# A change to a kernel

A Trainium2 kernel in Tile for eight cores. Each change is traced through the code before it is run; then its result is given, and at the end why.

## The inputs

From the reference program:

~~~python
kernel_name = 'mk_conv_seq_d2_conv_nchw512_r2_19dfc5'
~~~

The reference program's inputs, by name, type and shape, before any split over the cores:

~~~text
x: bfloat16 [16, 256, 32, 32]
L0_conv_gn_w: bfloat16 [256]
L0_conv_gn_b: bfloat16 [256]
L0_conv_qkv_w: bfloat16 [768, 256]
L0_conv_qkv_b: bfloat16 [768]
L0_conv_proj_w: bfloat16 [256, 256]
L0_conv_proj_b: bfloat16 [256]
L1_conv_router_w: bfloat16 [8, 256]
L1_conv_router_b: bfloat16 [8]
L1_conv_w1: bfloat16 [8, 64, 256, 1, 1]
L1_conv_w2: bfloat16 [8, 64, 64, 3, 3]
L1_conv_w3: bfloat16 [8, 256, 64, 1, 1]
L1_conv_g1: bfloat16 [64]
L1_conv_b1: bfloat16 [64]
L1_conv_m1: bfloat16 [64]
L1_conv_v1: bfloat16 [64]
L1_conv_g2: bfloat16 [64]
L1_conv_b2: bfloat16 [64]
L1_conv_m2: bfloat16 [64]
L1_conv_v2: bfloat16 [64]
L1_conv_g3: bfloat16 [256]
L1_conv_b3: bfloat16 [256]
L1_conv_m3: bfloat16 [256]
L1_conv_v3: bfloat16 [256]
~~~

## The kernel

This version passes the check below.

~~~python
import numpy as np
from concourse import mybir, bass
from concourse.libnrt import (PhysicalAddress, get_dma_mask_from_physical,
                              logical_to_physical_core_id)
DT = mybir.dt.bfloat16
F32 = mybir.dt.float32
ALU = mybir.AluOpType
ACT = mybir.ActivationFunctionType
ET = mybir.EngineType
def input_shard_spec():
    return {"x": (("core_a", "core_b", "hbm"), None, None, None)}
def phys_of(logical, node):
    return PhysicalAddress.from_phys(
        logical_to_physical_core_id(logical, node, trn_type="TRN2"), node_id=node)
class Kern:
    def __init__(self, tc, ins, outs):
        self.tc, self.nc, self.ins, self.out = tc, tc.nc, ins, outs[0]
    def evac(self, eng, out, in_, bias=None, relu=False, accum=None):
        nc = self.nc
        if eng == "a":
            func = ACT.Relu if relu else (ACT.Identity if bias is not None else ACT.Copy)
            kw = {}
            if bias is not None:
                kw["bias"] = bias
            if accum is not None:
                kw["accum_out"] = accum
            nc.scalar.activation(out, in_, func, **kw)
        else:
            if bias is None:
                nc.vector.tensor_copy(out, in_)
            elif relu:
                nc.vector.tensor_scalar(out, in_, bias, 0.0, ALU.add, ALU.max)
            elif accum is not None:
                nc.vector.tensor_scalar(out, in_, bias, None, ALU.add, ALU.add, accum_out=accum)
            else:
                nc.vector.tensor_scalar(out, in_, bias, None, ALU.add)
    def setup(self):
        nc, ins, cp, wp = self.nc, self.ins, self.const, self.work
        x = ins["x"]
        self.x = [cp.tile([128, 2, 1024], DT, name=f"x{i}") for i in range(2)]
        xq = [nc.sync, nc.scalar]
        for t in range(2):
            xq[t].dma_start(out=self.x[0][:, t], in_=x[0, t * 128:(t + 1) * 128].rearrange("p h w -> p (h w)"))
        eye = nc.inline_tensor(np.eye(128, dtype=np.float32), name="c_eye")
        d64 = (np.arange(128)[:, None] % 64 == np.arange(128)[None, :] % 64).astype(np.float32)
        bd = (np.arange(128)[:, None] // 8 == np.arange(128)[None, :] // 8).astype(np.float32) / 8.0
        d64t = nc.inline_tensor(d64, name="c_d64")
        bdt = nc.inline_tensor(bd, name="c_bd")
        self.ident = cp.tile([128, 128], DT, name="ident")
        self.d64 = cp.tile([128, 128], DT, name="d64")
        self.bd = cp.tile([128, 128], F32, name="bd")
        va = cp.tile([16, 128], DT, name="va")
        vb = cp.tile([64, 128], DT, name="vb")
        qw = cp.tile([128, 6, 256], DT, name="qw")
        warm = cp.tile([128, 512], DT, name="warm")
        nc.vector.memset(warm[:], 0.0)
        nc.gpsimd.dma_start(self.ident[:], eye[:])
        nc.sync.dma_start(out=qw[:], in_=ins["L0_conv_qkv_w"].rearrange("(k p) c -> p k c", p=128))
        nc.sync.dma_start(out=self.bd[:], in_=bdt[:])
        nc.sync.dma_start(out=va[0:2], in_=ins["L0_conv_gn_w"].rearrange("(k c) -> k c", c=128))
        nc.sync.dma_start(out=va[2:4], in_=ins["L0_conv_gn_b"].rearrange("(k c) -> k c", c=128))
        nc.sync.dma_start(out=va[4:10], in_=ins["L0_conv_qkv_b"].rearrange("(k c) -> k c", c=128))
        nc.sync.dma_start(out=va[10:12], in_=ins["L0_conv_proj_b"].rearrange("(k c) -> k c", c=128))
        nc.sync.dma_start(out=self.x[1][:], in_=x[1].rearrange("(t p) h w -> p t (h w)", p=128))
        nc.gpsimd.dma_start(self.d64[:], d64t[:])
        self.pw = pw = cp.tile([128, 2, 256], DT, name="pw")
        nc.sync.dma_start(out=pw[:], in_=ins["L0_conv_proj_w"].rearrange("(k p) c -> p k c", p=128))
        r = 0
        for n in ("g3", "b3", "m3", "v3"):
            nc.sync.dma_start(out=vb[r:r + 2], in_=ins["L1_conv_" + n].rearrange("(k c) -> k c", c=128))
            r += 2
        for n in ("g1", "b1", "m1", "v1", "g2", "b2", "m2", "v2"):
            for h in range(2):
                nc.sync.dma_start(out=vb[r:r + 1, h * 64:(h + 1) * 64], in_=ins["L1_conv_" + n].rearrange("(k c) -> k c", k=1))
            r += 1
        for t in range(2):
            nc.sync.dma_start(out=vb[r:r + 8], in_=ins["L1_conv_router_w"][:, t * 128:(t + 1) * 128])
            r += 8
        nvb = r
        rb = cp.tile([1, 8], DT, name="rb")
        nc.sync.dma_start(out=rb[:], in_=ins["L1_conv_router_b"].rearrange("(k c) -> k c", k=1))
        w1r = cp.tile([128, 4, 256], DT, name="w1r")
        w2r = cp.tile([128, 4, 576], DT, name="w2r")
        w3r = cp.tile([128, 8, 2, 64], DT, name="w3r")
        for t in range(2):
            nc.sync.dma_start(out=w3r[:, :, t], in_=ins["L1_conv_w3"][:, t * 128:(t + 1) * 128].rearrange("e p i a b -> p e (i a b)"))
        nc.sync.dma_start(out=w1r[:], in_=ins["L1_conv_w1"].rearrange("(k e) o i a b -> (e o) k (i a b)", e=2))
        nc.sync.dma_start(out=w2r[:], in_=ins["L1_conv_w2"].rearrange("(k e) o i a b -> (e o) k (i a b)", e=2))
        self.onesf = cp.tile([128, 128], F32, name="onesf")
        nc.gpsimd.memset(self.onesf[:], 1.0)
        self.onesb = cp.tile([128, 1], DT, name="onesb")
        nc.gpsimd.memset(self.onesb[:], 1.0)
        self.mhalf = cp.tile([128, 8], F32, name="mhalf")
        nc.gpsimd.memset(self.mhalf[:], -0.5)
        self.v = {i: wp.tile([128, 8, 4, 65], DT, name="v", bufs=2) for i in range(2)}
        for i in range(2):
            nc.gpsimd.memset(self.v[i][:, :, :, 64:65], 1.0)
        def warmup(n, rhs):
            ps = self.psM.tile([128, 512], F32, name="M", tag="M")
            for _ in range(n):
                nc.tensor.matmul(ps[:], warm[:, 0:128], rhs, start=True, stop=True)
        warmup(11, warm[:])
        x0 = self.x[0]
        mv = self.mv[0]
        junk = wp.tile([128, 1024], DT, name="junk")
        nc.scalar.activation(junk[:], x0[:, 1], ACT.Copy, scale=1.0 / 1024, accum_out=mv[:, 1, 0:1])
        nc.scalar.activation(junk[:], x0[:, 1], ACT.Square, scale=1.0 / 32, accum_out=mv[:, 1, 1:2])
        self.gn_stats(0, (0,))
        wT_ps = [self.psS.tile([128, 1024], DT, name="S", tag="S") for _ in range(2)]
        self.wT = [cp.tile([128, 768], DT, name=f"wT{t}") for t in range(2)]
        for t in range(2):
            for k in range(6):
                nc.tensor.transpose(wT_ps[t][:, k * 128:(k + 1) * 128], qw[:, k, t * 128:(t + 1) * 128], self.ident[:])
            if t == 0:
                g = self.gn_groups(0)
        self.evac("a", self.wT[0][:], wT_ps[0][:, 0:768])
        va_ps = self.psM.tile([128, 16], DT, name="M", tag="M")
        nc.tensor.transpose(va_ps[:, 0:12], va[0:12], self.ident[0:12, 0:12])
        warmup(6, warm[:])
        rstd = self.gn_rstd(g)
        self.vA = cp.tile([128, 12], F32, name="vA")
        self.evac("v", self.vA[:], va_ps[:, 0:12])
        self.evac("a", self.wT[1][:], wT_ps[1][:, 0:768])
        self.gn_apply(0, g, rstd)
        self.late = (pw, vb, nvb, rb, w1r, w2r, w3r)
    def late_small(self):
        nc, cp = self.nc, self.const
        pw, vb, nvb, rb, w1r, w2r, w3r = self.late
        vps = self.psM.tile([128, 64], DT, name="M", tag="M")
        nc.tensor.transpose(vps[:, 0:nvb], vb[0:nvb], self.ident[0:nvb, 0:nvb])
        vB = cp.tile([128, 64], F32, name="vB")
        self.evac("v", vB[:, 0:nvb], vps[:, 0:nvb])
        self.rwT = vB[:, 16:32].rearrange("p (k e) -> p k e", k=2)
        self.rwb = cp.tile([128, 2, 8], DT, name="rwb")
        nc.gpsimd.tensor_copy(self.rwb[:], self.rwT)
        gv = cp.tile([128, 4, 4], F32, name="gv")
        for i in range(4):
            nc.gpsimd.tensor_copy(gv[:, i, 0:2], vB[:, 2 * i:2 * i + 2])
            nc.gpsimd.tensor_copy(gv[:, i, 2:3], vB[:, 8 + i:9 + i])
            nc.gpsimd.tensor_copy(gv[:, i, 3:4], vB[:, 12 + i:13 + i])
        sc = cp.tile([128, 4], F32, name="bnsc")
        self.bnt = cp.tile([128, 4], F32, name="bnt")
        nc.gpsimd.tensor_scalar(sc[:], gv[:, 3], 1.0, 1e-5, ALU.mult, ALU.add)
        nc.gpsimd.tensor_tensor(sc[:], sc[:], self.mhalf[:, 0:4], ALU.pow)
        nc.gpsimd.tensor_mul(sc[:], sc[:], gv[:, 0])
        nc.gpsimd.tensor_mul(self.bnt[:], sc[:], gv[:, 2])
        nc.gpsimd.tensor_sub(self.bnt[:], gv[:, 1], self.bnt[:])
        w3s = cp.tile([128, 2, 8, 64], DT, name="w3s")
        self.w3s = w3s
        for t in range(2):
            nc.gpsimd.tensor_scalar(w3s[:, t], w3r[:, :, t], sc[:, t:t + 1], 1.0, ALU.mult, ALU.mult)
        self.w1 = cp.tile([128, 4, 256], DT, name="w1")
        self.w2 = cp.tile([128, 4, 9, 64], DT, name="w2")
        nc.gpsimd.tensor_scalar(self.w1[:], w1r[:], sc[:, 2:3], 1.0, ALU.mult, ALU.mult)
        for k in range(4):
            nc.gpsimd.tensor_scalar(self.w2[:, k], w2r[:, k].rearrange("p (i t) -> p t i", t=9), sc[:, 3:4], 1.0,
                                    ALU.mult, ALU.mult)
        self.h1 = [cp.tile([128, 34 * 34 + 8], DT, name=f"h1_{i}") for i in range(2)]
        for i in range(2):
            nc.gpsimd.memset(self.h1[i][:], 0.0)
    def late_pT(self):
        nc, cp, pw = self.nc, self.const, self.pw
        pps = self.psM.tile([128, 2, 256], DT, name="M", tag="M")
        self.pT = cp.tile([128, 2, 256], DT, name="pT")
        for t in range(2):
            for k in range(2):
                nc.tensor.transpose(pps[:, t, k * 128:(k + 1) * 128], pw[:, k, t * 128:(t + 1) * 128], self.ident[:])
        self.evac("v", self.pT[:], pps[:])
    def late_router(self):
        nc, cp = self.nc, self.const
        rb = self.late[3]
        ps = self.psM.tile([128, 2, 8], F32, name="M", tag="M")
        for ct in range(2):
            for k in range(2):
                nc.tensor.matmul(ps[:, ct], self.pw[:, k, ct * 128:(ct + 1) * 128], self.rwb[:, k], start=(k == 0), stop=(k == 1))
        self.MT = cp.tile([128, 2, 8], F32, name="MT")
        nc.vector.tensor_scalar(self.MT[:], ps[:], 1.0 / 1024, None, ALU.mult)
        self.B0 = cp.tile([128, 8], F32, name="B0")
        nc.gpsimd.memset(self.B0[:], 0.0)
        nc.gpsimd.tensor_copy(self.B0[0:1], rb[:])
        vb1k = cp.tile([128, 2], F32, name="vb1k")
        nc.gpsimd.tensor_scalar(vb1k[:], self.vA[:, 8:10], 1024.0, 0.0, ALU.mult, ALU.add)
        for hp in range(2):
            nc.vector.scalar_tensor_tensor(self.B0[:], self.MT[:, hp], vb1k[:, hp:hp + 1], self.B0[:], ALU.mult, ALU.add)
    def base(self, img):
        nc, wp = self.nc, self.work
        mp = wp.tile([128, 2], F32, name="mp", bufs=2)
        nc.vector.tensor_tensor(mp[:], self.mv[img][:, :, 0], self.vA[:, 10:12], ALU.add)
        b = self.B0
        for k in range(2):
            self.bases[img] = wp.tile([128, 8], F32, name=f"base{k}", bufs=2)
            nc.vector.scalar_tensor_tensor(self.bases[img][:], self.rwT[:, k], mp[:, k:k + 1], b[:], ALU.mult, ALU.add)
            b = self.bases[img]
        self.pr[img] = b
    def late_w3T(self, ks):
        nc = self.nc
        for k in ks:
            ps = self.psM.tile([128, 2, 128], DT, name="M", tag="M")
            for t in range(2):
                nc.tensor.transpose(ps[:, t], self.w3s[:, t, 2 * k:2 * k + 2], self.ident[:])
            self.evac("v", self.w3T[:, k].rearrange("p (t o) -> p t o", t=2), ps[:])
    def gn_stats(self, img, ts, cs=(0, 1)):
        nc, wp, x, mv = self.nc, self.work, self.x[img], self.mv[img]
        for t in ts:
            if 0 in cs:
                self.st = wp.tile([128, 2, 6], F32, name="gnst", bufs=2)
            st = self.st
            for c in cs:
                nc.vector.bn_stats(st[:, c], x[:, t, c * 512:(c + 1) * 512])
            if 1 not in cs:
                continue
            ma = wp.tile([128, 2], F32, name="gnma", bufs=2)
            nc.vector.bn_aggr(ma[:], st[:])
            nc.vector.scalar_tensor_tensor(mv[:, t, 1:2], ma[:, 0:1], ma[:, 0:1], ma[:, 1:2], ALU.mult, ALU.add)
            nc.vector.tensor_copy(mv[:, t, 0:1], ma[:, 0:1])
    def gn_groups(self, img):
        gps = self.psM.tile([128, 2, 2], F32, name="M", tag="M")
        self.nc.tensor.matmul(gps[:], self.bd[:], self.mv[img][:], start=True, stop=True)
        return gps
    def gn_rstd(self, gps):
        nc, wp = self.nc, self.work
        g = wp.tile([128, 2, 2], F32, name="gng", bufs=2)
        nc.vector.tensor_copy(g[:], gps[:])
        m2 = wp.tile([128, 2], F32, name="gnm2", bufs=2)
        var = wp.tile([128, 2], F32, name="gnvar", bufs=2)
        nc.vector.tensor_tensor(m2[:], g[:, :, 0], g[:, :, 0], ALU.mult)
        nc.vector.scalar_tensor_tensor(var[:], g[:, :, 1], 1e-5, m2[:], ALU.add, ALU.subtract)
        nc.vector.tensor_scalar(var[:], var[:], 1e-5, None, ALU.max)
        nc.gpsimd.tensor_tensor(var[:], var[:], self.mhalf[:, 0:2], ALU.pow)
        return g, var
    def gn_apply(self, img, gps, rstd):
        nc, wp, x = self.nc, self.work, self.x[img]
        g, var = rstd
        scl = wp.tile([128, 2], F32, name="gnscl", bufs=2)
        sh = wp.tile([128, 2], F32, name="gnsh", bufs=2)
        nc.vector.tensor_mul(scl[:], var[:], self.vA[:, 0:2])
        nc.vector.scalar_tensor_tensor(sh[:], g[:, :, 0], -1.0, scl[:], ALU.mult, ALU.mult)
        nc.vector.tensor_add(sh[:], sh[:], self.vA[:, 2:4])
        self.xn[img] = xn = wp.tile([128, 2, 1024], DT, name="xn", bufs=2)
        for mh in range(2):
            for t in range(2):
                c = slice(mh * 512, mh * 512 + 512)
                nc.vector.tensor_scalar(xn[:, t, c], x[:, t, c], scl[:, t:t + 1], sh[:, t:t + 1], ALU.mult, ALU.add)
    def gn1(self):
        g = self.gn_groups(1)
        self.gn_apply(1, g, self.gn_rstd(g))
    def qk(self, img, oc, mh, eng="v"):
        nc, xn = self.nc, self.xn[img]
        dst = (self.q if oc < 2 else self.k)[img]
        ps = self.psM.tile([128, 512], F32, name="M", tag="M")
        for t in range(2):
            nc.tensor.matmul(ps[:], self.wT[t][:, oc * 128:(oc + 1) * 128], xn[:, t, mh * 512:(mh + 1) * 512],
                             start=(t == 0), stop=(t == 1))
        self.evac(eng, dst[:, oc % 2, mh * 512:(mh + 1) * 512], ps[:], bias=self.vA[:, 4 + oc:5 + oc])
    def vproj(self, img, j):
        nc, xn, v = self.nc, self.xn[img], self.v[img]
        ps = self.psM.tile([128, 2, 256], F32, name="M", tag="M")
        for i in range(2):
            for t in range(2):
                nc.tensor.matmul(ps[:, i], xn[:, t, (j + i) * 128:(j + i + 1) * 128], self.wT[t][:, 512:768],
                                 start=(t == 0), stop=(t == 1))
        self.evac("v", v[:, j:j + 2, :, 0:64], ps[:].rearrange("p j (h d) -> p j h d", h=4))
    def attn_S(self, img, hp, mh, j):
        nc = self.nc
        S = self.psS.tile([128, 2, 512], F32, name="S", tag="S")
        q, k = self.q[img], self.k[img]
        for h in range(2):
            r = slice(h * 64, h * 64 + 64)
            nc.tensor.matmul(S[:, h], k[r, hp, j * 128:(j + 1) * 128], q[r, hp, mh * 512:(mh + 1) * 512],
                             start=True, stop=True)
        P = self.pP.tile([128, 2, 512], DT, name="P")
        nc.scalar.activation(P[:], S[:], ACT.Exp, scale=0.125)
        return P
    def attn_AV(self, img, hp, mh, j, P):
        nc = self.nc
        if j == 0:
            self.av = self.psA.tile([128, 2, 512], F32, name="A", tag="A")
        v = self.v[img]
        for h in range(2):
            for mt in range(4):
                nc.tensor.matmul(self.av[:, h, mt * 65:mt * 65 + 65], P[:, h, mt * 128:(mt + 1) * 128],
                                 v[:, j, hp * 2 + h], start=(j == 0 and mt == 0), stop=(j == 7 and mt == 3))
    def attn_norm(self, img, hp, mh):
        nc, wp = self.nc, self.work
        rec = self.rec[img][:, mh * 2 + hp]
        av = self.av[:, :, 0:260].rearrange("p h (m d) -> p h m d", d=65)
        nc.vector.reciprocal(rec, av[:, :, :, 64:65])
        on = wp.tile([128, 4, 2, 64], DT, name="on", bufs=2)
        for h in range(2):
            nc.vector.tensor_tensor(on[:, :, h], av[:, h, :, 0:64], rec[:, h].to_broadcast([128, 4, 64]), ALU.mult)
        return on
    def attn_tr(self, img, hp, mh, on, eng="v"):
        nc, wp = self.nc, self.work
        ps = self.psM.tile([128, 512], F32, name="M", tag="M")
        cs, tp = ps[:, 511:512], ps[:, 0:256].bitcast(DT)
        for mt in range(4):
            nc.tensor.matmul(cs, on[:, mt], self.onesb[:], start=(mt == 0), stop=(mt == 3))
        for mt in range(4):
            nc.tensor.transpose(tp[:, mt * 128:(mt + 1) * 128], on[:, mt], self.ident[:])
        pr = wp.tile([128, 8], F32, name=f"pr{img}", bufs=4)
        nc.vector.scalar_tensor_tensor(pr[:], self.MT[:, hp], cs, self.pr[img][:], ALU.mult, ALU.add)
        self.pr[img] = pr
        self.evac(eng, self.oT[img][:, hp, mh * 512:(mh + 1) * 512], tp, bias=self.vA[:, 8 + hp:9 + hp])
    def flag(self, img):
        nc, wp = self.nc, self.work
        rec = self.rec[img][:].rearrange("p u h m o -> p (u h m o)")
        low = wp.tile([128, 32], F32, name="glow")
        cnt = wp.tile([128, 1], F32, name="gcnt")
        good = wp.tile([128, 32], F32, name="ggood")
        nc.vector.tensor_scalar(low[:], rec, 1e25, None, ALU.is_le)
        nc.vector.scalar_tensor_tensor(good[:], rec, 1e-25, low[:], ALU.is_ge, ALU.mult, accum_out=cnt[:])
        ps = self.psM.tile([1, 1], F32, name="M", tag="M")
        nc.tensor.matmul(ps[:], cnt[:], self.onesf[:, 0:1], start=True, stop=True)
        n = wp.tile([1, 1], mybir.dt.int32, name="gn_ok", bufs=2)
        nc.vector.tensor_copy(n[:], ps[:])
        self.count[img] = n
    def guard_rows(self, img, hp, mh, h, mt, on):
        nc, wp = self.nc, self.work
        q, k, v = self.q[img], self.k[img], self.v[img]
        r = slice(h * 64, h * 64 + 64)
        m = slice(mh * 512 + mt * 128, mh * 512 + mt * 128 + 128)
        mx = wp.tile([128, 3], F32, name="gmx")
        S = [self.psM.tile([128, 512], F32, name="M", tag="M") for _ in range(2)]
        for c in range(2):
            nc.tensor.matmul(S[c][:], q[r, hp, m], k[r, hp, c * 512:(c + 1) * 512], start=True, stop=True)
            nc.vector.tensor_reduce(mx[:, c:c + 1], S[c][:], mybir.AxisListType.X, ALU.max)
        nc.vector.tensor_tensor(mx[:, 2:3], mx[:, 0:1], mx[:, 1:2], ALU.max)
        nc.vector.tensor_scalar(mx[:, 2:3], mx[:, 2:3], -0.125, None, ALU.mult)
        P = wp.tile([128, 8, 128], DT, name="gP")
        for c in range(2):
            nc.scalar.activation(P[:, 4 * c:4 * c + 4], S[c][:].rearrange("p (j n) -> p j n", j=4), ACT.Exp,
                                 scale=0.125, bias=mx[:, 2:3])
        tp = self.psM.tile([128, 8, 128], DT, name="M", tag="M")
        for j in range(8):
            nc.tensor.transpose(tp[:, j], P[:, j], self.ident[:])
        PT = wp.tile([128, 8, 128], DT, name="gPT")
        nc.vector.tensor_copy(PT[:], tp[:])
        av = self.psM.tile([128, 65], F32, name="M", tag="M")
        for j in range(8):
            nc.tensor.matmul(av[:], PT[:, j], v[:, j, hp * 2 + h], start=(j == 0), stop=(j == 7))
        rec = wp.tile([128, 1], F32, name="grec")
        nc.vector.reciprocal(rec[:], av[:, 64:65])
        nc.vector.tensor_scalar(on[:, mt, h], av[:, 0:64], rec[:], None, ALU.mult)
    def guard(self, img):
        tc, wp = self.tc, self.work
        n = self.nc.values_load(self.count[img][0:1, 0:1], min_val=0, max_val=4096)
        with tc.If(n < 4096, preferred_fallthrough_block=False):
            self.pr[img] = self.bases[img]
            for mh in range(2):
                for hp in range(2):
                    on = wp.tile([128, 4, 2, 64], DT, name="gon")
                    for h in range(2):
                        for mt in range(4):
                            self.guard_rows(img, hp, mh, h, mt, on)
                    self.attn_tr(img, hp, mh, on)
                for oc in range(2):
                    self.proj(img, mh, oc)
            for _ in self.conv(img):
                pass
    def proj(self, img, mh, oc):
        nc = self.nc
        oT, x, x1 = self.oT[img], self.x[img], self.x1[img]
        ps = self.psM.tile([128, 512], F32, name="M", tag="M")
        cols = slice(mh * 512, mh * 512 + 512)
        for t in range(2):
            nc.tensor.matmul(ps[:], self.pT[:, t, oc * 128:(oc + 1) * 128], oT[:, t, cols], start=(t == 0), stop=(t == 1))
        nc.vector.scalar_tensor_tensor(x1[:, oc, cols], ps[:], self.vA[:, 10 + oc:11 + oc], x[:, oc, cols], ALU.add, ALU.add)
    def router(self, img):
        nc, wp = self.nc, self.work
        lg = self.psM.tile([128, 4], F32, name="M", tag="M")
        pr = self.pr[img][:].rearrange("p (k e) -> p e k", e=2)
        for h in range(2):
            nc.tensor.matmul(lg[h * 64:h * 64 + 64], self.onesf[:, 0:64], pr[:, h], start=True, stop=True)
        rs = wp.tile([128, 4], F32, name="rs")
        nc.scalar.activation(rs[:], lg[:], ACT.Tanh, scale=0.5)
        nc.vector.tensor_scalar(rs[:], rs[:], 0.5, 0.5, ALU.mult, ALU.add)
        self.R = wp.tile([128, 4, 128], DT, name="R")
        for k in range(4):
            nc.vector.tensor_scalar(self.R[:, k], self.d64[:], rs[:, k:k + 1], None, ALU.mult)
    def mix1(self, eng="v"):
        nc = self.nc
        self.W1 = self.work.tile([128, 2, 128], DT, name="W1")
        ps = self.psM.tile([128, 2, 128], F32, name="M", tag="M")
        for t in range(2):
            for k in range(4):
                nc.tensor.matmul(ps[:, t], self.w1[:, k, t * 128:(t + 1) * 128], self.R[:, k], start=(k == 0), stop=(k == 3))
        self.evac(eng, self.W1[:], ps[:])
    def mix2(self):
        nc = self.nc
        self.W2 = self.work.tile([128, 6, 64], DT, name="W2")
        ps = self.psM.tile([128, 3, 64], F32, name="M", tag="M")
        for kh in range(3):
            for k in range(4):
                nc.tensor.matmul(ps[:, kh], self.w2[:, k, 3 * kh:3 * kh + 2], self.R[:, k, 0:64], start=(k == 0), stop=(k == 3))
        self.evac("v", self.W2[:, 0:3], ps[:])
        yield
        ps = self.psM.tile([64, 3, 64], F32, name="M", tag="M")
        for kh in range(3):
            for k in range(4):
                nc.tensor.matmul(ps[:, kh], self.w2[:, k, 3 * kh + 2], self.R[:, k, 0:64], start=(k == 0), stop=(k == 3))
        self.evac("v", self.W2[0:64, 3:6], ps[:])
        yield
    def mix3(self, eng="v"):
        nc = self.nc
        self.W3 = self.work.tile([128, 256], DT, name="W3")
        ps = self.psM.tile([128, 256], F32, name="M", tag="M")
        for k in range(4):
            nc.tensor.matmul(ps[:], self.R[:, k], self.w3T[:, k], start=(k == 0), stop=(k == 3))
        self.evac(eng, self.W3[:], ps[:])
    def conv1(self, img, mh, tail):
        nc, x1 = self.nc, self.x1[img]
        h1v = self.h1v[img]
        ps = self.psM.tile([128, 512], F32, name="M", tag="M")
        for t in range(2):
            nc.tensor.matmul(ps[:], self.W1[:, t], x1[:, t, mh * 512:(mh + 1) * 512], start=(t == 0), stop=(t == 1))
        psv = ps[:].rearrange("p (r c) -> p r c", c=32)
        r0 = 1 + mh * 16
        self.evac("v", h1v[0:64, r0:r0 + 16, 1:33], psv[0:64], bias=self.bnt[0:64, 2:3], relu=True)
        self.evac("a" if tail else "v", h1v[64:128, r0:r0 + 16, 0:32], psv[64:128], bias=self.bnt[64:128, 2:3], relu=True)
    def conv2(self, img, tail):
        nc = self.nc
        h1v = self.h1v[img]
        ps = self.psM.tile([128, 512], F32, name="M", tag="M")
        for i in range(6):
            kh = i % 3
            for c in range(2):
                r0 = kh + 16 * c
                if i < 3:
                    lhsT, rhs = self.W2[:, kh], h1v[:, r0:r0 + 16, 0:32]
                else:
                    lhsT, rhs = self.W2[0:64, 3 + kh], h1v[0:64, r0:r0 + 16, 2:34]
                nc.tensor.matmul(ps[c * 64:c * 64 + 64], lhsT, rhs, start=(i == 0), stop=(i == 5))
            if i in (1, 3):
                yield
        self.h2 = h2 = self.work.tile([128, 512], DT, name="h2")
        if tail:
            for eng, c in (("a", slice(0, 256)), ("v", slice(256, 512))):
                self.evac(eng, h2[:, c], ps[:, c], bias=self.bnt[:, 3:4], relu=True)
        else:
            self.evac("v", h2[:], ps[:], bias=self.bnt[:, 3:4], relu=True)
        yield
    def conv3(self, img, oc):
        nc, x1, y = self.nc, self.x1[img], self.y[img]
        pss = [self.psM.tile([128, 512], F32, name="M", tag="M") for _ in range(2)]
        for c in range(2):
            r = slice(c * 64, c * 64 + 64)
            nc.tensor.matmul(pss[c][:], self.W3[r, oc * 128:(oc + 1) * 128], self.h2[r], start=True, stop=True)
        for c in range(2):
            cols = slice(c * 512, c * 512 + 512)
            nc.vector.scalar_tensor_tensor(y[:, oc, cols], pss[c][:], self.bnt[:, oc:oc + 1], x1[:, oc, cols], ALU.add, ALU.add)
        nc.vector.tensor_scalar(y[:, oc], y[:, oc], 0.0, None, ALU.max)
    def conv(self, img):
        self.h1v[img] = self.h1[img][:, 0:34 * 34].rearrange("p (r c) -> p r c", c=34)
        self.router(img)
        yield
        self.mix1()
        yield
        yield from self.mix2()
        self.mix3()
        yield
        for mh in range(2):
            self.conv1(img, mh, False)
            yield
        yield from self.conv2(img, False)
        for oc in range(2):
            self.conv3(img, oc)
            yield
    def tail(self):
        nc, wp, img = self.nc, self.work, 1
        self.h1v[img] = self.h1[img][:, 0:34 * 34].rearrange("p (r c) -> p r c", c=34)
        x, x1, y, oT = self.x[img], self.x1[img], self.y[img], self.oT[img]
        cols = slice(512, 1024)
        pp = self.psS.tile([128, 2, 512], F32, name="S", tag="S")
        for oc in range(2):
            nc.tensor.matmul(pp[:, oc], self.ident[:], x[:, oc, cols], start=True, stop=False)
            nc.tensor.matmul(pp[:, oc], self.pT[:, 0, oc * 128:(oc + 1) * 128], oT[:, 0, cols], start=False, stop=False)
        on = self.ons.pop()
        self.attn_tr(img, 1, 1, on, "a")
        self.router(img)
        for oc in range(2):
            nc.tensor.matmul(pp[:, oc], self.pT[:, 1, oc * 128:(oc + 1) * 128], oT[:, 1, cols], start=False, stop=True)
            self.evac("av"[oc], x1[:, oc, cols], pp[:, oc], bias=self.vA[:, 10 + oc:11 + oc])
        self.mix1("v")
        self.conv1(img, 0, True)
        for _ in self.mix2():
            pass
        self.conv1(img, 1, True)
        self.mix3("a")
        pss = [self.psS.tile([128, 2, 512], F32, name="S", tag="S") for _ in range(2)]
        for oc in range(2):
            for c in range(2):
                nc.tensor.matmul(pss[oc][:, c], self.ident[:], x1[:, oc, c * 512:(c + 1) * 512], start=True, stop=False)
        for _ in self.conv2(img, True):
            pass
        self.flag(img)
        for oc in range(2):
            for c in range(2):
                r = slice(c * 64, c * 64 + 64)
                nc.tensor.matmul(pss[oc][:, c], self.W3[r, oc * 128:(oc + 1) * 128], self.h2[r], start=False, stop=True)
            for c in range(2):
                self.evac("av"[c], y[:, oc, c * 512:(c + 1) * 512], pss[oc][:, c], bias=self.bnt[:, oc:oc + 1], relu=True)
    ORDER = ((0, 0), (0, 1), (1, 0), (1, 1), (4, 0), (2, 0), (5, 0), (3, 0), (4, 1), (6, 0), (5, 1), (7, 0), (2, 1), (3, 1),
             (6, 1), (7, 1))
    def send(self, cc, img):
        nc, tc, out = self.nc, self.tc, self.out
        y, ev = self.y[img], self.every[img]
        for arm in tc.SwitchCoreId([ET.Pool, ET.SP]):
            me = arm.logical % 8
            base = arm.logical - me
            pa = [phys_of(base + s, arm.node_id_4) for s in range(8)]
            sem = lambda s, oc: cc.sems[1 + img * 14 + (s - 1) * 2 + oc]
            if me:
                mask = get_dma_mask_from_physical(arm.pa.phys, pa[0].phys)
                for oc in range(2):
                    cc.remote_dma(ev[oc][:, me - 1], y[:, oc], remote_sem=sem(me, oc), pid=pa[0].pnc,
                                  routing_id=pa[0].rid, dma_engine_mask=mask)
            else:
                for s, oc in self.ORDER:
                    src = y[:, oc]
                    if s:
                        n = bin(get_dma_mask_from_physical(pa[s].phys, pa[0].phys)).count("1")
                        src = ev[oc][:, s - 1]
                        cc.wait_inc(sem(s, oc), n, acquire=[src])
                    nc.sync.dma_start(out=out[2 * s + img, oc * 128:oc * 128 + 128].rearrange("p h w -> p (h w)"), in_=src)
    def run(self):
        tc, nc = self.tc, self.nc
        self.xn, self.q, self.k, self.h1v, self.pr, self.bases, self.count = {}, {}, {}, {}, {}, {}, {}
        with (tc.sbuf_pool(name="const", bufs=1) as self.const,
              tc.sbuf_pool(name="work", bufs=1) as self.work,
              tc.sbuf_pool(name="pp", bufs=8) as self.pP,
              tc.psum_pool(name="psS", bufs=2) as self.psS,
              tc.psum_pool(name="psA", bufs=1) as self.psA,
              tc.psum_pool(name="psM", bufs=2) as self.psM):
            cp = self.const
            mk = lambda n, shape, dt=DT: [cp.tile(shape, dt, name=f"{n}{i}") for i in range(2)]
            self.oT, self.x1, self.y = mk("oT", [128, 2, 1024]), mk("x1_", [128, 2, 1024]), mk("y", [128, 2, 1024])
            self.q, self.k = mk("q", [128, 2, 1024]), mk("k", [128, 2, 1024])
            self.mv, self.rec = mk("mv", [128, 2, 2], F32), mk("rec", [128, 4, 2, 4, 1], F32)
            self.w3T = cp.tile([128, 4, 256], DT, name="w3T")
            self.every = [[cp.tile([128, 7, 1024], DT, name=f"ev{i}{o}") for o in range(2)] for i in range(2)]
            evs = [e[:] for pair in self.every for e in pair]
            with tc.manual_schedule(engines={ET.PE, ET.DVE, ET.Activation}):
                self.setup()
                self.qk(0, 0, 0, "v")
                self.qk(0, 2, 0, "a")
            with tc.collective(replica_groups=[list(range(8))], shared_outs=evs, sems=29) as cc:
                passed = cc.remote_sem_update_broadcast(cc.sems[0]).ins
                with tc.manual_schedule(engines={ET.PE, ET.DVE}):
                    self.attend(cc)
                    self.tail()
                self.guard(1)
                self.send(cc, 1)
                cc.wait_inc(cc.sems[0], passed.remote_sem_inc(), acquire=evs)
    def attend(self, cc):
        steps = [(i, hp, mh, j) for i in range(2) for mh in range(2) for hp in range(2) for j in range(8)]
        ons = self.ons = []
        cv = self.conv(0)
        nxt = lambda: next(cv, None)
        qk, vp = self.qk, self.vproj
        def tr(img, hp, mh):
            self.attn_tr(img, hp, mh, ons.pop(0))
        def fin0():
            self.guard(0)
            self.send(cc, 0)
        st = self.gn_stats
        fill = {
            0: [(qk, 0, 2, 1), (vp, 0, 0)],
            1: [(vp, 0, 2), (vp, 0, 4), (self.late_small,)],
            2: [(vp, 0, 6), (qk, 0, 1, 0)],
            3: [(qk, 0, 3, 0), (self.late_pT,)],
            4: [(qk, 0, 3, 1), (self.late_router,)],
            5: [(qk, 0, 0, 1), (self.base, 0), (st, 1, (0,), (0,))],
            6: [(tr, 0, 0, 0), (st, 1, (0,), (1,))],
            7: [(qk, 0, 1, 1), (st, 1, (1,), (0,))],
            8: [(self.late_w3T, (0, 1)), (st, 1, (1,), (1,))],
            9: [(self.late_w3T, (2, 3)), (self.base, 1)],
            10: [(tr, 0, 1, 0), (self.gn1,)],
            11: [(self.proj, 0, 0, 0)],
            12: [(self.proj, 0, 0, 1)],
            13: [(qk, 1, 0, 0)],
            14: [(tr, 0, 0, 1), (qk, 1, 2, 0)],
            15: [(qk, 1, 2, 1)],
            16: [(vp, 1, 0), (vp, 1, 2)],
            17: [(vp, 1, 4), (vp, 1, 6)],
            18: [(tr, 0, 1, 1), (qk, 1, 1, 0)],
            19: [(self.proj, 0, 1, 0), (qk, 1, 3, 0), (nxt,)],
            20: [(self.proj, 0, 1, 1), (nxt,)],
            21: [(qk, 1, 3, 1), (nxt,)],
            22: [(tr, 1, 0, 0), (nxt,)],
            23: [(qk, 1, 0, 1), (nxt,)],
            24: [(nxt,), (nxt,)],
            25: [(nxt,), (self.flag, 0)],
            26: [(tr, 1, 1, 0), (nxt,)],
            27: [(qk, 1, 1, 1), (nxt,)],
            28: [(nxt,), (nxt,)],
            29: [(fin0,), (self.proj, 1, 0, 0)],
            30: [(tr, 1, 0, 1), (self.proj, 1, 0, 1)],
        }
        pend = []
        def do_av():
            s, P = pend.pop(0)
            self.attn_AV(*s, P)
            if s[3] == 7:
                ons.append(self.attn_norm(*s[:3]))
        for p in range(32):
            n = 2 * p
            pend.append((steps[n], self.attn_S(*steps[n])))
            if p == 0:
                pend.append((steps[1], self.attn_S(*steps[1])))
            for _ in range(2 if p > 1 else 0):
                do_av()
            for f, *a in fill.get(p, ()):
                f(*a)
            if p:
                pend.append((steps[n + 1], self.attn_S(*steps[n + 1])))
        while pend:
            do_av()
def kernel(tc, ins, outs):
    Kern(tc, ins, outs).run()
~~~

## The check

Each version is built for the chip and then run in the instruction-level simulator with its race detector on. The run must end, and the outputs must be finite and agree with the reference within bounds. A version can fail by a data race, a semaphore race, a deadlock, NaN or inf, wrong values, a read of memory that it has not written, or a refusal by the build. The simulator fills memory that was never written with NaN and refuses most reads of bytes that still belong to an earlier tile. Tile gives a tile its slot at its first write; tiles of one tag take their slots in the order in which the code first writes them, while other ready work may be reordered; a deadlock over slots is found when the kernel is built. The race detector takes semaphore waits and drains, with what follows from them, as order. Queue order serves between TensorE's matmuls and transposes, except in the row-tile case below; on another engine it does not order a compute instruction's write after an earlier compute instruction's read, whatever the distance. It also counts as data races, when nothing orders them, two engines on one PSUM bank and 32-partition quadrant, reads included; two matmuls from different row tiles of one tiling mode into one bank and quadrant; and two Pool instructions in which different Q7 cores both read or both write the same 16 partitions, the cores being counted from each operand's start partition. A wait on an engine's compute instruction covers its earlier compute instructions. Most reads of SBUF or PSUM bytes last written under another tensor's name are refused, padding included.

## Change 1, to the kernel above

~~~diff
--- before.py
+++ after.py
@@ -52,7 +52,7 @@
         va = cp.tile([16, 128], DT, name="va")
         vb = cp.tile([64, 128], DT, name="vb")
         qw = cp.tile([128, 6, 256], DT, name="qw")
-        warm = cp.tile([128, 512], DT, name="warm")
+        self.warm = warm = cp.tile([128, 512], DT, name="warm")
         nc.vector.memset(warm[:], 0.0)
         nc.gpsimd.dma_start(self.ident[:], eye[:])
         nc.sync.dma_start(out=qw[:], in_=ins["L0_conv_qkv_w"].rearrange("(k p) c -> p k c", p=128))
@@ -314,15 +314,15 @@
         n = wp.tile([1, 1], mybir.dt.int32, name="gn_ok", bufs=2)
         nc.vector.tensor_copy(n[:], ps[:])
         self.count[img] = n
-    def guard_rows(self, img, hp, mh, h, mt, on):
+    def guard_rows(self, img, mt, hp, h, on):
         nc, wp = self.nc, self.work
         q, k, v = self.q[img], self.k[img], self.v[img]
         r = slice(h * 64, h * 64 + 64)
-        m = slice(mh * 512 + mt * 128, mh * 512 + mt * 128 + 128)
+        nc.vector.tensor_copy(self.qz[r, h], q[r, hp, bass.ds(mt * 128, 128)])
         mx = wp.tile([128, 3], F32, name="gmx")
         S = [self.psM.tile([128, 512], F32, name="M", tag="M") for _ in range(2)]
         for c in range(2):
-            nc.tensor.matmul(S[c][:], q[r, hp, m], k[r, hp, c * 512:(c + 1) * 512], start=True, stop=True)
+            nc.tensor.matmul(S[c][:], self.qz[:, h], k[:, hp, c * 512:(c + 1) * 512], start=True, stop=True)
             nc.vector.tensor_reduce(mx[:, c:c + 1], S[c][:], mybir.AxisListType.X, ALU.max)
         nc.vector.tensor_tensor(mx[:, 2:3], mx[:, 0:1], mx[:, 1:2], ALU.max)
         nc.vector.tensor_scalar(mx[:, 2:3], mx[:, 2:3], -0.125, None, ALU.mult)
@@ -340,23 +340,28 @@
             nc.tensor.matmul(av[:], PT[:, j], v[:, j, hp * 2 + h], start=(j == 0), stop=(j == 7))
         rec = wp.tile([128, 1], F32, name="grec")
         nc.vector.reciprocal(rec[:], av[:, 64:65])
-        nc.vector.tensor_scalar(on[:, mt, h], av[:, 0:64], rec[:], None, ALU.mult)
-    def guard(self, img):
+        nc.vector.tensor_scalar(on[:, hp, bass.ds(mt, 1), h].rearrange("p a d -> p (a d)"), av[:, 0:64], rec[:], None, ALU.mult)
+    def guard(self, img, projs, conv):
         tc, wp = self.tc, self.work
         n = self.nc.values_load(self.count[img][0:1, 0:1], min_val=0, max_val=4096)
         with tc.If(n < 4096, preferred_fallthrough_block=False):
+            on = wp.tile([128, 2, 8, 2, 64], DT, name="gon")
+            self.qz = wp.tile([128, 2, 128], DT, name="gqz")
+            self.nc.vector.memset(self.qz[:], 0.0)
+            with tc.For_i(0, 8) as mt:
+                for hp in range(2):
+                    for h in range(2):
+                        self.guard_rows(img, mt, hp, h, on)
             self.pr[img] = self.bases[img]
             for mh in range(2):
                 for hp in range(2):
-                    on = wp.tile([128, 4, 2, 64], DT, name="gon")
-                    for h in range(2):
-                        for mt in range(4):
-                            self.guard_rows(img, hp, mh, h, mt, on)
-                    self.attn_tr(img, hp, mh, on)
-                for oc in range(2):
-                    self.proj(img, mh, oc)
-            for _ in self.conv(img):
-                pass
+                    self.attn_tr(img, hp, mh, on[:, hp, 4 * mh:4 * mh + 4])
+                if mh in projs:
+                    for oc in range(2):
+                        self.proj(img, mh, oc)
+            if conv:
+                for _ in self.conv(img):
+                    pass
     def proj(self, img, mh, oc):
         nc = self.nc
         oT, x, x1 = self.oT[img], self.x[img], self.x1[img]
@@ -470,23 +475,32 @@
         self.h1v[img] = self.h1[img][:, 0:34 * 34].rearrange("p (r c) -> p r c", c=34)
         x, x1, y, oT = self.x[img], self.x1[img], self.y[img], self.oT[img]
         cols = slice(512, 1024)
-        pp = self.psS.tile([128, 2, 512], F32, name="S", tag="S")
+        bank = lambda: self.psS.tile([128, 2, 512], F32, name="S", tag="S")
+        pp = bank()
+        idle = bank()
+        def spin(n):
+            for _ in range(n):
+                nc.tensor.matmul(idle[:, 0], self.warm[:, 0:128], self.warm[:], start=True, stop=True)
         for oc in range(2):
             nc.tensor.matmul(pp[:, oc], self.ident[:], x[:, oc, cols], start=True, stop=False)
             nc.tensor.matmul(pp[:, oc], self.pT[:, 0, oc * 128:(oc + 1) * 128], oT[:, 0, cols], start=False, stop=False)
-        on = self.ons.pop()
-        self.attn_tr(img, 1, 1, on, "a")
+        spin(3)
+        self.attn_tr(img, 1, 1, self.ons.pop(), "a")
+        spin(1)
         self.router(img)
         for oc in range(2):
             nc.tensor.matmul(pp[:, oc], self.pT[:, 1, oc * 128:(oc + 1) * 128], oT[:, 1, cols], start=False, stop=True)
-            self.evac("av"[oc], x1[:, oc, cols], pp[:, oc], bias=self.vA[:, 10 + oc:11 + oc])
+        for oc in range(2):
+            self.evac("a", x1[:, oc, cols], pp[:, oc], bias=self.vA[:, 10 + oc:11 + oc])
+        spin(3)
         self.mix1("v")
+        m2 = self.mix2()
+        next(m2)
         self.conv1(img, 0, True)
-        for _ in self.mix2():
-            pass
+        next(m2)
         self.conv1(img, 1, True)
         self.mix3("a")
-        pss = [self.psS.tile([128, 2, 512], F32, name="S", tag="S") for _ in range(2)]
+        pss = [bank(), bank()]
         for oc in range(2):
             for c in range(2):
                 nc.tensor.matmul(pss[oc][:, c], self.ident[:], x1[:, oc, c * 512:(c + 1) * 512], start=True, stop=False)
@@ -548,7 +562,7 @@
                 with tc.manual_schedule(engines={ET.PE, ET.DVE}):
                     self.attend(cc)
                     self.tail()
-                self.guard(1)
+                self.guard(1, (0, 1), True)
                 self.send(cc, 1)
                 cc.wait_inc(cc.sems[0], passed.remote_sem_inc(), acquire=evs)
     def attend(self, cc):
@@ -559,8 +573,7 @@
         qk, vp = self.qk, self.vproj
         def tr(img, hp, mh):
             self.attn_tr(img, hp, mh, ons.pop(0))
-        def fin0():
-            self.guard(0)
+        def send0():
             self.send(cc, 0)
         st = self.gn_stats
         fill = {
@@ -582,18 +595,18 @@
             15: [(qk, 1, 2, 1)],
             16: [(vp, 1, 0), (vp, 1, 2)],
             17: [(vp, 1, 4), (vp, 1, 6)],
-            18: [(tr, 0, 1, 1), (qk, 1, 1, 0)],
-            19: [(self.proj, 0, 1, 0), (qk, 1, 3, 0), (nxt,)],
-            20: [(self.proj, 0, 1, 1), (nxt,)],
-            21: [(qk, 1, 3, 1), (nxt,)],
+            18: [(tr, 0, 1, 1), (self.flag, 0), (qk, 1, 1, 0)],
+            19: [(qk, 1, 3, 0), (self.guard, 0, (0,), False), (nxt,)],
+            20: [(self.proj, 0, 1, 0), (self.proj, 0, 1, 1)],
+            21: [(nxt,), (qk, 1, 3, 1), (nxt,)],
             22: [(tr, 1, 0, 0), (nxt,)],
             23: [(qk, 1, 0, 1), (nxt,)],
             24: [(nxt,), (nxt,)],
-            25: [(nxt,), (self.flag, 0)],
+            25: [(nxt,), (nxt,)],
             26: [(tr, 1, 1, 0), (nxt,)],
-            27: [(qk, 1, 1, 1), (nxt,)],
-            28: [(nxt,), (nxt,)],
-            29: [(fin0,), (self.proj, 1, 0, 0)],
+            27: [(nxt,), (nxt,)],
+            28: [(send0,), (qk, 1, 1, 1)],
+            29: [(self.proj, 1, 0, 0)],
             30: [(tr, 1, 0, 1), (self.proj, 1, 0, 1)],
         }
         pend = []
~~~

### Trace

1. Hunks in order.
   - `setup`: `warm` is also kept as `self.warm`.
   - `guard_rows`: `mt` becomes a loop register. One head's q rows are copied into `self.qz`, the S matmul contracts over 128 rows, and the result goes to `on[:, hp, ds(mt,1), h]`.
   - `guard`: new arguments `projs` and `conv`. `gon` grows to [128,2,8,2,64], `gqz` is new, and there is a `For_i(0, 8)`. `proj` and `conv` inside the If become optional.
   - `tail`: two psS tiles `pp` and `idle`, spin matmuls, both evacuations on "a", `mix2` split in two.
   - `run`: `guard(1, (0, 1), True)`.
   - `attend`: `fin0` becomes `send0`. `flag(0)` moves to step 18, `guard(0, (0,), False)` to 19, the `proj` calls for mh 1 to 20, and the `nxt` calls are redistributed.

2. `self.warm`: same const tile, written by `nc.vector.memset(warm[:], 0.0)`. It is bufs=1 and its tag is not reused, so the tail may read it.

3. `guard_rows` operands. `self.qz[r, h]` is [64,128] bf16 and `q[r, hp, bass.ds(mt * 128, 128)]` is [64,128]. Partitions match (0 or 64).
   For h=0, rows 64..127 of `qz[:, 0]` stay at the memset zeros; for h=1, rows 0..63 do. The 128-row contraction with `k[:, hp]` therefore gives only head h.
   Trips: mt=0 covers columns 0..127, mt=4 covers 512..639, mt=7 covers 896..1023, inside 1024. Is any of `qz` unwritten? No: the whole tile is memset before the loop.

4. Output of the loop. `on[:, hp, ds(mt,1), h]` is [128,1,64], rearranged to [128,64], matching `av[:, 0:64]`. All 8×2×2 blocks are written. `attn_tr` receives `on[:, hp, 4*mh:4*mh+4]`, a [128,4,2,64] view, as before. `gon` goes from 1024 to 4096 bytes and `gqz` adds 512, so growth is about 3.5 KiB per partition.

5. psM slots in `guard_rows`: two S tiles, released after the Exp reads; then `tp`, then `av`. At most two are live, as before, so bufs=2 suffices.

6. `tail` slots. psS has 2 slots: `pp` is first written, then `idle` by `spin(3)`. `pss[0]` and `pss[1]` come after the evacuations of `pp` and the last spin, so both can be freed. `idle` is never read, and its writers are all TensorE matmuls on full rows, ordered by their queue. ScalarE's reads of `pp[:, 0]` and `pp[:, 1]` each depend on the closing matmul of that bank, and Tile places the waits. The cycle suspicion closes.

7. `mix2` in the tail: the first `next` fills `W2[:, 0:3]`, the second `W2[0:64, 3:6]`. Both precede `conv2`, so nothing is missing.

8. Generator count. `conv` yields router 1, mix1 1, mix2 2, mix3 1, conv1 2, conv2 3, conv3 2 = 12. The `nxt` calls: 19:1, 21:2, 22:1, 23:1, 24:2, 25:2, 26:1, 27:2 = 12. So `send0` at 28 follows both `conv3` calls. At 26, `tr(1,1,0)` takes one psM tile while `conv2` holds another: two slots, enough.

9. `flag(0)` at 18: it reads `rec[0]`, filled by four `attn_norm` calls. `tr(0,1,1)` just before it pops the fourth `on`, so the fourth norm has been issued. Closed.

10. `guard(0, (0,), False)` at 19. What does code after the If take from inside it? `oT[0]` and `x1[0]` are const tiles that the normal path also wrote, so a skipped If leaves correct contents. `proj(0,1,*)` at 20 reads `oT` after the guard. Those close.

11. Does a Python attribute change as well? Inside the If, `self.pr[img] = self.bases[img]` runs while the code is being traced, and each `attn_tr` does `pr = wp.tile([128, 8], F32, name=f"pr{img}", bufs=4)` and `self.pr[img] = pr`. These are trace-time assignments, independent of n. After the If, `self.pr[0]` names the fourth tile created inside it.

12. Next on step 19's list is `(nxt,)`, the first advance of `conv(0)`, which calls `self.router(0)`: `pr = self.pr[img][:].rearrange(...)`, then `nc.tensor.matmul(lg[...], self.onesf[:, 0:64], pr[:, h], ...)`. The matmul stands outside the If and reads the tile whose only writer, `scalar_tensor_tensor(pr[:], ...)`, stands inside it.
    In the earlier version `guard(0)` came after the main conv and ran its own conv within the If, so no outside reader existed.

13. Is the If taken? `n` counts 128×32 = 4096 reciprocals within 1e-25..1e25. The drawn inputs are normalised before attention, so all 4096 are expected to be good, `n < 4096` is false and the body is skipped. The tile read by `router` is then never written on this run.

14. Could the bytes still be right? Tag `pr0` has 4 slots. The main path made four tiles (steps 6, 10, 14, 18) and the guard makes four more. If slots go round in order, guard tile 4 lands on main tile 4's slot, whose bytes hold the correct sums. But those bytes were last written under the earlier tile. The check refuses such a read of bytes that still belong to an earlier tile, whichever of the four slots is chosen. All four slots were used by the main path. So the read is refused rather than giving wrong numbers.

15. `guard(1, (0, 1), True)`: the in-If `pr` is read by the in-If `conv`, and of what the guard writes, `send` after it reads only `y[1]`, which the tail writes. That one is sound.

16. `For_i` inside the If within the manual schedule: the printed lines show nothing that forbids it. The cost of its back edge is irrelevant when the If is skipped.

17. Weighing. Slots, shapes, generator count and tail ordering close. The fault of steps 11 to 14 is met on every schedule in which the guard is skipped: image 0's router reads a `pr0` tile written only inside the untaken If. The forecast is a refused read of bytes belonging to an earlier tile; less likely is a build objection to the loop, or a pass if the simulator treats the same-tag slot as one tensor.

Verdict before the run: it reads memory that it has not written, or goes out of bounds (chance of passing: 13 in 100).

### Result

The version read memory that it had not written, or went out of bounds.

~~~text
concourse.bass_interp.WorkerFailure: Worker process crashed during simulation: 1 (exit code 1), 2 (exit code 1), 3 (exit code 1), 4 (exit code 1), 5 (exit code 1), 6 (exit code 1), 7 (exit code 1), 8 (exit code 1)
Worker 1 raised RuntimeError: Attempt to read data for sbuf tensor pr0_1294 (id: 158) accessed memory that's potentially conflicting with
- pr0_868 (line 300, id: 120)
(The other
~~~

## Trying a fix

Steps 11 to 14 found this: unwritten `pr0_1294` is a guard tile read by `router`; `pr0_868` is an earlier `pr0` tile holding its bytes. The message is cut. The repair must name one tile valid on both paths, so the guard's last sum overwrites the main path's fourth tile.

~~~diff
--- before.py
+++ after.py
@@ -290,5 +290,5 @@
             nc.vector.tensor_tensor(on[:, :, h], av[:, h, :, 0:64], rec[:, h].to_broadcast([128, 4, 64]), ALU.mult)
         return on
-    def attn_tr(self, img, hp, mh, on, eng="v"):
+    def attn_tr(self, img, hp, mh, on, eng="v", pr=None):
         nc, wp = self.nc, self.work
         ps = self.psM.tile([128, 512], F32, name="M", tag="M")
@@ -298,5 +298,6 @@
         for mt in range(4):
             nc.tensor.transpose(tp[:, mt * 128:(mt + 1) * 128], on[:, mt], self.ident[:])
-        pr = wp.tile([128, 8], F32, name=f"pr{img}", bufs=4)
+        if pr is None:
+            pr = wp.tile([128, 8], F32, name=f"pr{img}", bufs=4)
         nc.vector.scalar_tensor_tensor(pr[:], self.MT[:, hp], cs, self.pr[img][:], ALU.mult, ALU.add)
         self.pr[img] = pr
@@ -353,8 +354,10 @@
                     for h in range(2):
                         self.guard_rows(img, mt, hp, h, on)
+            kept = self.pr[img]
             self.pr[img] = self.bases[img]
             for mh in range(2):
                 for hp in range(2):
-                    self.attn_tr(img, hp, mh, on[:, hp, 4 * mh:4 * mh + 4])
+                    self.attn_tr(img, hp, mh, on[:, hp, 4 * mh:4 * mh + 4],
+                                 pr=kept if mh and hp else None)
                 if mh in projs:
                     for oc in range(2):
~~~

With the If skipped, `self.pr[0]` still names the tile written at step 18; with it taken, the fourth guard sum replaces those bytes. The guard now makes three new `pr0` tiles beside the live fourth one, which fits `bufs=4`, so no slot cycle is expected. The other values crossing the If are const tiles. What remains is a fault hidden later, in the tail or the sends; shapes, the 12 advances and the psM slots recount cleanly. Chance of passing: 84 in 100.

The patched version read memory that it had not written, or went out of bounds.

~~~text
concourse.bass_interp.WorkerFailure: Worker process crashed during simulation: 1 (exit code 1), 2 (exit code 1), 3 (exit code 1), 4 (exit code 1), 5 (exit code 1), 6 (exit code 1), 7 (exit code 1), 8 (exit code 1)
Worker 1 raised RuntimeError: Attempt to read data for sbuf tensor q1_119 (id: 13) accessed memory that's uninitialized
(The other workers' errors are in this exception's `raised`, and on stderr.)
~~~

### A second try, on top of the first

The first fault is gone: in TensorE's order `router(0)` of entry 19 comes before this read, and the message now names `q1_119`, uninitialized. It gives no byte range; the code does. For image 1, `hp`=1, `mh`=1, the steps are numbers 32+24=56 to 63. At p=28, n=56, and the loop calls `attn_S(*steps[56])` before it walks `fill[28]`. That call reads `q[1]` at `hp` 1, columns 512 to 1023, whose only writer is `qk(1, 1, 1)`. The change moved that call from entry 27 to 28, one read too late. The repair must issue it before step 56. Entry 27, its old place, suffices, since that iteration's last read is step 55 with `hp`=0. Recounted, every other `qk` precedes its first `attn_S`.

~~~diff
--- before.py
+++ after.py
@@ -608,6 +608,6 @@
             25: [(nxt,), (nxt,)],
             26: [(tr, 1, 1, 0), (nxt,)],
-            27: [(nxt,), (nxt,)],
-            28: [(send0,), (qk, 1, 1, 1)],
+            27: [(qk, 1, 1, 1), (nxt,), (nxt,)],
+            28: [(send0,)],
             29: [(self.proj, 1, 0, 0)],
             30: [(tr, 1, 0, 1), (self.proj, 1, 0, 1)],
~~~

`qk(1, 1, 1)` now precedes step 56. Its psM tile is evacuated before `conv3` takes its two, and `conv2` has closed its tile at 26, so two slots serve. The twelve advances still end at 27, before `send0`. Value projections, norms and `tr` calls also recount in order. The risk left is in the tail, the sends or a race that neither run reached; its slots and operands look sound. Chance of passing: 88 in 100.

The patched version passed the check.

The run confirms both orders on the path where the guard is skipped; the body inside the If did not run, and the patched version was not run on a chip. The last patch cures the second fault by restoring the write before the read. It gives up only the one-entry delay of `qk(1, 1, 1)`; entry 25 or 26 would also serve. The first patch is proven only together with it, and its `kept` write inside the If is untested. The first try expected any fault left to lie in the tail or the sends; it lay in the entries of `attend`.

## Why change 1 failed

The rule for the first fault is the stated check: most reads of bytes that still belong to an earlier tile are refused, the router's here among them. A Python name rebound while an If body is traced stays rebound after the join, whatever `n` is. In the first kernel the router of `conv(0)` was traced before `guard(0)`, and the guard ran its own conv inside the If, so no reader outside it took the guard's sum.

The second fault falls under the check's rule against reading memory that the version has not written. In each iteration `attn_S(*steps[n])` precedes the fill entry of the same number, so a producer in entry p comes too late for step 2p.

Chip harm of the first fault is unclear (not run): the sums are right only if the slot is that of the fourth main tile, which no printed line fixes.

The trace in hindsight. Steps 11 to 14 decided the first fault and hold. Step 13 rested on an expectation about the inputs, which the result supports. Step 14's slot order was conditional; the message shows only that an earlier `pr0` tile held the bytes. The trace counted the `nxt` calls but did not follow the move of `(qk, 1, 1, 1)` from entry 27 to 28, so it missed the second fault. The build objection to `For_i` under the If that step 17 kept open did not come: the build accepted the loop. The patched version keeps the loop.

To carry over. When a conditional block is moved ahead of a later consumer, check each Python name rebound inside it: the consumer after the join will read the tile made in the branch, written or not. When a schedule table is rearranged, check each moved producer against its first reader, including a read that the loop issues before the entry of the same number.
